# A change to a kernel

A Trainium2 kernel in raw Bass. Each change is traced through the code before it is run; then its result is given, and at the end why.

## The inputs

From the reference program:

~~~python
kernel_name = 'mk_cond_seq_d1_seqx_r2_9217c8'
~~~

The reference program's inputs, by name, type and shape:

~~~text
x: float32 [2, 2048, 576]
cond_1152: float32 [2, 576]
L0_cond_g1: float32 [1]
L0_cond_g2: float32 [1]
L0_cond_qkv_w: float32 [1728, 576]
L0_cond_qkv_b: float32 [1728]
L0_cond_qg: float32 [1]
L0_cond_kg: float32 [1]
L0_cond_proj_w: float32 [576, 576]
L0_cond_proj_b: float32 [576]
L0_cond_fc1_w: float32 [2304, 576]
L0_cond_fc1_b: float32 [2304]
L0_cond_fc2_w: float32 [576, 2304]
L0_cond_fc2_b: float32 [576]
L0_cond_ada_w: float32 [3456, 576]
L0_cond_ada_b: float32 [3456]
~~~

## The kernel

This version passes the check below. Parts that the changes do not touch are left out, as marked.

~~~python
from contextlib import ExitStack
import concourse.bass as bass
import numpy as np
from concourse import mybir
F32 = mybir.dt.float32
F32R = mybir.dt.float32r
ACT = mybir.ActivationFunctionType
ALU = mybir.AluOpType
AX = mybir.AxisListType
P = 128
B, N, D = 2, 2048, 576
H, HD = 16, 36
F = 4 * D
KF = D // P
TL = D - KF * P
KC = KF + 1
DP = KC * P
BLK = 512
NIT = N // BLK
TPB = BLK // P
NT = N // P
FC = F // P
PAIRS = H // 2
PW = 3 * 2 * HD
QK = 2 * 2 * HD
SW = PW + 4
PKW = 3 * HD + 2
PKS = 112
VW = 64 + HD + 1
EPS = 1e-12
MAX_FREE = 60.0
SHIFT_MSA, SCALE_MSA, GATE_MSA, SHIFT_MLP, SCALE_MLP, GATE_MLP = range(6)
def wait(eng, sem, value):
    if isinstance(value, int) and value <= 0:
        return
    eng.wait_ge(sem, value)
def iterate(eng, count, body):
    body(0, True, False)
    with eng.Fori(1, count - 1) as it:
        body(it, False, False)
    body(count - 1, False, True)
def passes(k, w_hi, w_lo, a_hi, a_lo):
    return ((w_hi, a_hi), (w_lo, a_hi), (w_hi, a_lo)) if k < KF else ((w_hi, a_hi), (w_lo, a_hi))
def low(eng, hi, lo, full, k):
    if k < KF:
        return eng.tensor_tensor(lo[:, k], full, f32(hi[:, k]), ALU.subtract)
    return eng.tensor_tensor(hi[TL:P, k], full[TL:P], f32(hi[TL:P, k]), ALU.subtract)
def lows(eng, hi, lo, full):
    eng.tensor_tensor(lo, full[:, 0:KF], f32(hi[:, 0:KF]), ALU.subtract)
# ... lines 50 to 56 stand in the diff
    with ExitStack() as ctx:
        ps = ctx.enter_context(nc.psum_tensor("ps", [P, 8, 512], F32))
        def sb(stack, name, shape, dt=F32):
            return stack.enter_context(nc.sbuf_tensor(name, shape, dt))
        ident = sb(ctx, "ident", [P, P])
        ones = sb(ctx, "ones", [P, P], F32R)
        mod = sb(ctx, "mod", [P, 6, KC, B])
        gate_b = sb(ctx, "gate_b", [P, 2, KC, B])
        gain = sb(ctx, "gain", [P, 4])
        qscale = sb(ctx, "qscale", [P, 1])
        bound = sb(ctx, "bound", [P, 1])
        unbounded = sb(ctx, "unbounded", [P, 1], mybir.dt.int32)
# ... lines 69 to 94 stand in the diff
        bias = sb(st, "bias", [P, NP * PIECE])
        xb = sb(st, "xb", [P, 2, KC, BLK])
        tmp = sb(st, "tmp", [P, KC, BLK])
        rb = sb(st, "rb", [P, BLK])
        h_hi = sb(st, "h_hi", [P, 2, KC, BLK], F32R)
        h_lo = sb(st, "h_lo", [P, 2, KF, BLK], F32R)
        stage = sb(st, "stage", [P, 2, PAIRS, SW])
# ... lines 102 to 117 stand in the diff
        qkv_mm, evac_done, sqt_done, red_done = sem("qkv_mm"), sem("evac_done"), sem("sqt_done"), sem("red_done")
# ... lines 119 to 146 stand in the diff
                            sp.wait_ge(xr_done, B * it + r + 1)
# ... lines 148 to 160 stand in the diff
            def _(pool):
                pool.memset(ident[:], 0.0).then_inc(setup, 1)
# ... lines 163 to 218 stand in the diff
                    wait(act, red_done, tt)
                    act.activation(sqb[:], stage[:, t % 2, :, 0:QK], ACT.Square).then_inc(sqt_done, 1)
                    act.wait_ge(red_done, tt + 1)
                    act.activation(rt[:], ssb[:], ACT.Sqrt).then_inc(rt_done, 1)
# ... lines 223 to 241 stand in the diff
            def _(dve):
                dve.memset(ones32[:], 1.0).then_inc(ones_done, 1)
                dve.wait_ge(ones_done, 1)
                dve.tensor_copy(ones[:], ones32[:]).then_inc(ones_done, 1)
                dve.wait_ge(c_exp, 1)
                dve.tensor_scalar(c_e[:], c_e[:], 1.0, None, ALU.add).then_inc(c_one, 1)
                dve.wait_ge(c_one, 1)
# ... lines 249 to 255 stand in the diff
                dve.wait_ge(gain_a, 1)
                dve.tensor_scalar(bound[:], qscale[:], -1.0, qscale[:, 0:1], ALU.mult, ALU.max).then_inc(gain_c, 1)
                dve.wait_ge(gain_c, 1)
# ... lines 259 to 285 stand in the diff
                    dve.wait_ge(t_max, tt + 1)
                    dve.reciprocal(rt[:], rt[:]).then_inc(t_rec, 1)
                    dve.wait_ge(t_rec, tt + 1)
                    dve.tensor_scalar(rt[:, :, 0:2], rt[:, :, 0:2], qscale[:, 0:1], None, ALU.mult).then_inc(t_scl, 1)
                    dve.wait_ge(t_scl, tt + 1)
# ... lines 291 to 324 stand in the diff
                    dve.tensor_tensor(gate_b[:, j], mod[:, g], b_t[:].unsqueeze(2).to_broadcast([P, KC, B]),
# ... lines 326 to 340 stand in the diff
                    for k in range(KC):
                        for part in (h_hi, h_lo)[:2 if k < KF else 1]:
# ... lines 343 to 359 stand in the diff
                                for q in (2 * h, 2 * h + 1):
# ... lines 361 to 377 stand in the diff
        def sem(name):
            return ctx.enter_context(nc.semaphore("b_" + name))
        pair = sb(st, "pair", [P, B, NT, SW])
        kT = sb(st, "kT", [PKW, B, 2, N], F32R)
        qT = sb(st, "qT", [PKW, 2, 2, BLK], F32R)
        vp = sb(st, "vp", [P, B, NT, VW])
        prob = sb(st, "prob", [P, 4, 2 * BLK])
        qpack = sb(st, "qpack", [P, TPB, 2, PKS], F32R)
        kpack = sb(st, "kpack", [P, TPB, 2, PKS], F32R)
        osb = sb(st, "osb", [VW, BLK])
        rl = sb(st, "rl", [P, TPB, 2])
        ofin = sb(st, "ofin", [P, 2, TPB, 2, HD])
        w2_raw = sb(st, "w2_raw", [P, 2, D])
        cst = sb(st, "cst", [P, TPB, 2, 2])
        mx_hi = sb(st, "mx_hi", [P, 1], F32R)
        mx = sb(st, "mx", [P, 4])
        pair_ld = [sem(f"pair_ld{j}") for j in range(B)]
        w2_ld = [sem(f"w2_ld{j}") for j in range(2)]
        vzero, cst_done, rows_done = sem("vzero"), sem("cst_done"), sem("rows_done")
        q_hi, q_pack, k_hi, k_pack = sem("q_hi"), sem("q_pack"), sem("k_hi"), sem("k_pack")
        tp, qT_done, kT_done, v_done = sem("tp"), sem("qT_done"), sem("kT_done"), sem("v_done")
        s_mm, exp_done, pv_mm = sem("s_mm"), sem("exp_done"), sem("pv_mm")
        o_evac, ot_mm, rl_done, o_fin = sem("o_evac"), sem("ot_mm"), sem("rl_done"), sem("o_fin")
        o_dma = [sem(f"o_dma{j}") for j in range(2)]
        w2hi_done, w2lo_done = sem("w2hi_done"), sem("w2lo_done")
        TP, OT = ps[0:PKW, 6, :], ps[:, 7, :].rearrange("p (t c) -> p t c", t=TPB)
# ... lines 404 to 407 left out
        kx = prob[0:HD, 0:2].rearrange("p a b -> p (a b)")
        qt_tile = prob[:, 2, 0:2 * HD]
        qx = osb[0:HD, 0:P]
        SC = ps[:, 0:4, :].rearrange("p a b -> p (a b)")
        QX = ps[0:2 * HD, 6, 0:P]
        def row_maxima_sync(sp):
# ... lines 414 to 416 left out
            def store(it, r):
                n = it + PAIRS * r
                sp.wait_ge(m_out, 2 * NT * n + 2 * NT)
                sp.dma_start(qkv_s[r * NT:(r + 1) * NT, :, bass.ds(SW * it + PW, SW - PW)]
                             .rearrange("t p c -> p t c"), pair[:, 0, :, PW:SW]).then_inc(m_st, 16)
# ... lines 422 to 428 left out
        def row_maxima_tensor(pe):
            for r in range(B):
                with pe.Fori(0, PAIRS) as it:
                    n = it + PAIRS * r
                    pe.wait_ge(m_ld, 16 * n + 16)
                    for h in range(2):
                        pe.wait_ge(m_max, NT * (2 * n + h) + 1)
                        for t in range(NT):
                            mm = pe.transpose(SC[0:2 * HD, t * P:(t + 1) * P], pair[:, 0, t, (2 + h) * HD:(4 + h) * HD], ident[:])
                        mm.then_inc(m_kt, 1)
                        with pe.Fori(0, NT) as qt:
                            j = NT * (2 * n + h) + qt
                            pe.wait_ge(m_q, j + 1)
                            pe.transpose(QX, qt_tile, ident[:]).then_inc(m_qt, 1)
# ... lines 443 to 445 left out
                            for b in range(4):
                                mm = pe.matmul(ps[:, b, :], qx, kx[:, b * BLK:(b + 1) * BLK], start=True, stop=True)
                            mm.then_inc(m_s, 1)
        def row_maxima_vector(dve):
            dve.memset(mx[:], 0.0).then_inc(m_max, 1)
            for r in range(B):
                with dve.Fori(0, PAIRS) as it:
                    n = it + PAIRS * r
                    for h in range(2):
                        dve.wait_ge(m_kt, 2 * n + h + 1)
                        dve.tensor_copy(kx, SC[0:HD]).then_inc(m_kx, 1)
                        with dve.Fori(0, NT) as qt:
# ... lines 458 to 461 left out
                            dve.tensor_copy(qx, QX[0:HD]).then_inc(m_qx, 1)
                            dve.wait_ge(m_s, j + 1)
                            dve.tensor_reduce(mx[:, 0:1], SC, AX.X, ALU.max).then_inc(m_max, 1)
                            dve.wait_ge(m_max, j + 2)
                            dve.tensor_scalar(mx[:, 1:2], mx[:, 0:1], -1.0, None, ALU.mult).then_inc(m_neg, 1)
# ... lines 467 to 470 left out
                            dve.tensor_tensor(mx[:, 3:4], mx[:, 1:2], f32(mx_hi[:]), ALU.subtract).then_inc(m_lo, 1)
# ... lines 472 to 730 left out
def proj_phase(nc, ctx, sb, ps, o_s, xT, wp, x1_s, ident, mod, gate_b):
    with ExitStack() as st:
        def sem(name):
            return ctx.enter_context(nc.semaphore("c_" + name))
        ob = sb(st, "ob", [P, B, TPB, DP])
        xb = sb(st, "cxb", [P, B, KC, BLK])
# ... lines 737 to 744 left out
        x_ld = [sem(f"x_ld{j}") for j in range(B)]
        whi_done, wlo_done = sem("whi_done"), sem("wlo_done")
# ... lines 747 to 848 left out
def mlp_phase(nc, ctx, sb, ps, x1_s, w1, outT, ones, mod, gate_b, gain, f1b_t, w2_hi, w2_lo):
    K_SQ, K_SS, K_REC, K_H = 3, 8, 9, 12
    with ExitStack() as st:
        def sem(name):
            return ctx.enter_context(nc.semaphore("d_" + name))
        x1 = sb(st, "x1", [P, B, KC, BLK])
        tmp = sb(st, "dtmp", [P, KC, BLK])
        rb = sb(st, "drb", [P, BLK])
        h_hi = sb(st, "dh_hi", [P, B, KC, BLK], F32R)
        h_lo = sb(st, "dh_lo", [P, B, KF, BLK], F32R)
# ... lines 859 to 866 left out
        x_ld = [sem(f"x_ld{j}") for j in range(B)]
        w1_ld = [sem(f"w1_ld{j}") for j in range(2)]
        w1hi_done, w1lo_done = sem("w1hi_done"), sem("w1lo_done")
        sq_done, sqhi_done, sqlo_done, ss_done = sem("sq_done"), sem("sqhi_done"), sem("sqlo_done"), sem("ss_done")
        nrm_done, r_max, r_rec, r_done, xr_done = sem("nrm_done"), sem("r_max"), sem("r_rec"), sem("r_done"), sem("xr_done")
        aff_done, hhi_done, hlo_done = sem("aff_done"), sem("hhi_done"), sem("hlo_done")
# ... lines 873 to 876 left out
        RB = ps[:, 7, :]
        with nc.Block() as block:
# ... lines 879 to 912 left out
            def act_h(act, i, r, m):
                act.wait_ge(xr_done, KC * i + m + 1)
                act.activation(tmp[:, m], tmp[:, m], ACT.Identity, bias=mod[:, SHIFT_MLP, m, r:r + 1],
                               scale=mod[:, SCALE_MLP, m, r:r + 1]).then_inc(aff_done, 1)
# ... lines 917 to 919 left out
            def _(act):
# ... lines 921 to 931 left out
                def gelu(i, k, early):
# ... lines 933 to 939 left out
                    act.activation(a_hi[:, slot], ps[:, 5 + slot, :], ACT.Gelu_apprx_tanh,
                                   bias=f1b_t[:, k:k + 1]).then_inc(gelu_done, 1)
                def gates(i, r, early):
                    act.wait_ge(fc2_mm, FC * (i + 1))
                    for m in range(KC):
# ... lines 945 to 947 left out
                        act.activation(gated[:, (r + m) % 2], ps[:, m, :], ACT.Identity,
                                       bias=gate_b[:, 1, m, r:r + 1], scale=mod[:, GATE_MLP, m, r:r + 1]).then_inc(gate_done, 1)
                def body(it, first, last):
                    for r in range(B):
                        i = B * it + r
                        more = not (last and r == 1)
# ... lines 954 to 976 left out
            def _(dve):
# ... lines 978 to 980 left out
                def reciprocal(i, part):
                    half = slice(part * BLK // 2, (part + 1) * BLK // 2)
                    if part == 0:
                        dve.wait_ge(nrm_done, i + 1)
                        dve.tensor_scalar(rb[:], rb[:], EPS, None, ALU.max).then_inc(r_max, 1)
                        dve.wait_ge(r_max, i + 1)
                    dve.reciprocal(rb[:, half], rb[:, half]).then_inc(r_rec, 1)
                    if part == 1:
                        dve.wait_ge(r_rec, 2 * i + 2)
                        dve.tensor_scalar(rb[:], rb[:], float(D) ** 0.5, gain[:, 1:2], ALU.mult, ALU.mult).then_inc(r_done, 1)
                def normed(i, r, m):
                    if m == 0:
                        dve.wait_ge(r_done, i + 1)
                    dve.tensor_tensor(tmp[:, m], x1[:, r, m], rb[:], ALU.mult).then_inc(xr_done, 1)
                def h_low(i, r, m):
                    dve.wait_ge(hhi_done, KC * i + m + 1)
                    low(dve, h_hi[:, r], h_lo[:, r], tmp[:, m], m).then_inc(hlo_done, 1)
                def split_w1(slot, count):
                    dve.wait_ge(w1hi_done, count + 1)
                    dve.tensor_tensor(w1_lo[:, slot], w1_raw[:, slot], f32(w1_hi[:, slot]), ALU.subtract).then_inc(w1lo_done, 1)
# ... lines 1001 to 1010 left out
                def add_x1(i, r):
                    for m in range(KF):
                        dve.wait_ge(gate_done, KC * i + m + 1)
                        dve.tensor_tensor(x1[:, r, m], x1[:, r, m], gated[:, (r + m) % 2], ALU.add).then_inc(out_done, 1)
                    dve.wait_ge(gate_done, KC * (i + 1))
                    dve.tensor_copy(tail[:], gated[TL:P, r]).then_inc(tail_done, 1)
                    dve.tensor_tensor(x1[0:TL, r, KF], x1[0:TL, r, KF], gated[0:TL, r], ALU.add).then_inc(tail_done, 1)
                    dve.wait_ge(tail_done, 2 * i + 2)
                    dve.tensor_tensor(x1[0:TL, r, KF], x1[0:TL, r, KF], tail[:], ALU.add).then_inc(out_done, 1)
                def body(it, first, last):
                    for r in range(B):
                        i = B * it + r
                        more = not (last and r == 1)
                        for k in range(FC):
                            j, slot = FC * i + k, k % 2
                            dve.wait_ge(gelu_done, j + 1)
                            dve.tensor_tensor(a_lo[:, slot], act32[:, slot], f32(a_hi[:, slot]), ALU.subtract).then_inc(alo_done, 1)
# ... lines 1028 to 1043 left out
            def _(pe):
                def sum_squares(i, r):
                    pe.wait_ge(sqlo_done, KC * (i + 1))
                    wait(pe, nrm_done, i)
                    for k in range(KC):
                        for part in (h_hi, h_lo)[:2 if k < KF else 1]:
                            mm = pe.matmul(RB, ones[:], part[:, r, k], start=k == 0 and part is h_hi, stop=k == KF)
                    mm.then_inc(ss_done, 1)
                def fc1(i, r, k, early):
                    j, slot = FC * i + k, k % 2
                    if k == 0:
                        pe.wait_ge(hlo_done, KC * (i + 1))
# ... lines 1056 to 1058 left out
                    for c in range(KC):
                        for n, (w, a) in enumerate(passes(c, w1_hi, w1_lo, h_hi, h_lo)):
                            mm = pe.matmul(ps[:, 5 + slot, :], w[:, slot, c], a[:, r, c], start=c == 0 and n == 0,
                                           stop=c == KF and n == 1)
                    mm.then_inc(fc1_mm, 1)
                sum_squares(0, 0)
                fc1(0, 0, 0, True)
                def body(it, first, last):
                    for r in range(B):
                        i = B * it + r
                        more = not (last and r == 1)
                        for k in range(FC):
# ... lines 1071 to 1073 left out
                            elif more:
                                fc1(i + 1, 1 - r, 0, False)
                            if k == K_SS and more:
                                sum_squares(i + 1, 1 - r)
                            pe.wait_ge(alo_done, j + 1)
                            for m in range(KC):
                                if k == 0 and not (first and r == 0):
                                    pe.wait_ge(gate_done, KC * (i - 1) + m + 1)
                                parts = ((w2_hi, a_hi), (w2_lo, a_hi), (w2_hi, a_lo)) if m < KF else (
                                    (w2_hi, a_hi), (w2_hi, a_lo))
                                for n, (w, a) in enumerate(parts):
                                    mm = pe.matmul(ps[:, m, :], w[:, k, m * P:(m + 1) * P], a[:, slot],
                                                   start=k == 0 and n == 0, stop=k == FC - 1 and n == len(parts) - 1)
                            mm.then_inc(fc2_mm, 1)
                iterate(pe, NIT, body)
def columns(a):
    return np.concatenate([a, a[..., KF * P:]], axis=-1)
def rows(a):
    a = columns(a.swapaxes(0, -1)).swapaxes(0, -1)
    return np.ascontiguousarray(a.reshape((KC, P) + a.shape[1:]).swapaxes(0, 1))
def by_pair(a):
    return a.reshape((3, PAIRS, 2 * HD) + a.shape[1:]).swapaxes(0, 1).reshape(a.shape)
def kernel(x, cond_1152, L0_cond_g1, L0_cond_g2, L0_cond_qkv_w, L0_cond_qkv_b, L0_cond_qg, L0_cond_kg, L0_cond_proj_w,
           L0_cond_proj_b, L0_cond_fc1_w, L0_cond_fc1_b, L0_cond_fc2_w, L0_cond_fc2_b, L0_cond_ada_w, L0_cond_ada_b):
# ... lines 1098 to 1110 stand in the diff
        "wp": rows(columns(n(L0_cond_proj_w).T)),
        "pb": rows(n(L0_cond_proj_b)),
        "w1": np.ascontiguousarray(rows(n(L0_cond_fc1_w).T).reshape(P, KC, FC, P).transpose(2, 0, 1, 3)),
        "f1b": np.ascontiguousarray(n(L0_cond_fc1_b).reshape(FC, P).T),
        "w2": np.ascontiguousarray(n(L0_cond_fc2_w).T.reshape(FC, P, D).transpose(1, 0, 2)),
        "f2b": f2b,
        "g1": n(L0_cond_g1), "g2": n(L0_cond_g2), "qg": n(L0_cond_qg), "kg": n(L0_cond_kg),
    }
# ... lines 1119 to 1125 stand in the diff
~~~

## The check

Each version is built for the chip and then run in the instruction-level simulator with its race detector on. The run must end, and the outputs must be finite and agree with the reference within bounds. A version can fail by a data race, a semaphore race, a deadlock, NaN or inf, wrong values, a read of memory that it has not written, or a refusal by the build. The simulator fills memory that was never written with NaN and refuses most reads of bytes that still belong to an earlier tile.

## Change 1, to the kernel above

~~~diff
--- before.py
+++ after.py
@@ -50,7 +50,7 @@
     return low(eng, hi, lo, full[:, KF], KF)
 def f32(ap):
     return ap.bitcast(F32)
-def build(nc, xT, cT, ada, adab, wqkv, qkvb, wp, pb, w1, f1b, w2, f2b, gains, outT):
+def build(nc, xT, cT, ada, adan, adab, wqkv, qkvb, wp, pb, w1, f1b, w2, f2b, gains, outT):
     qkv_s = nc.dram_tensor("qkv_scratch", (B * NT, P, PAIRS * SW), F32, kind="Internal").ap()
     o_s = nc.dram_tensor("o_scratch", (B * NT, P, D), F32, kind="Internal").ap()
     x1_s = nc.dram_tensor("x1_scratch", (P, KC, B * N), F32, kind="Internal").ap()
@@ -69,26 +69,29 @@
         pb_t = sb(ctx, "pb_t", [P, KC])
         f2b_t = sb(ctx, "f2b_t", [P, KC])
         f1b_t = sb(ctx, "f1b_t", [P, FC])
-        qkv_phase(nc, ctx, sb, ps, xT, cT, ada, adab, wqkv, qkvb, pb, f1b, f2b, gains, qkv_s,
+        qkv_phase(nc, ctx, sb, ps, xT, cT, ada, adan, adab, wqkv, qkvb, pb, f1b, f2b, gains, qkv_s,
                   ident, ones, mod, gate_b, gain, qscale, bound, unbounded, pb_t, f2b_t, f1b_t)
         w2_hi = sb(ctx, "w2_hi", [P, FC, DP], F32R)
         w2_lo = sb(ctx, "w2_lo", [P, FC, KF * P], F32R)
         attention_phase(nc, ctx, sb, ps, qkv_s, o_s, w2, ident, unbounded, w2_hi, w2_lo)
         proj_phase(nc, ctx, sb, ps, o_s, xT, wp, x1_s, ident, mod, gate_b)
         mlp_phase(nc, ctx, sb, ps, x1_s, w1, outT, ones, mod, gate_b, gain, f1b_t, w2_hi, w2_lo)
-def qkv_phase(nc, ctx, sb, ps, xT, cT, ada, adab, wqkv, qkvb, pb, f1b, f2b, gains, qkv_s,
+def qkv_phase(nc, ctx, sb, ps, xT, cT, ada, adan, adab, wqkv, qkvb, pb, f1b, f2b, gains, qkv_s,
               ident, ones, mod, gate_b, gain, qscale, bound, unbounded, pb_t, f2b_t, f1b_t):
     PIECE = 2 * PW
     NP = PAIRS // 2
     with ExitStack() as st:
         def sem(name):
             return ctx.enter_context(nc.semaphore("a_" + name))
-        aw = sb(st, "aw", [P, 2, KC, DP])
+        aw = sb(st, "aw", [P, 2, KC * DP])
         adab_t = sb(st, "adab_t", [P, 6 * KC])
         c_t = sb(st, "c_t", [P, KC, B])
         c_e = sb(st, "c_e", [P, KC, B])
         c_s = sb(st, "c_s", [P, KC, B])
+        c_b = sb(st, "c_b", [P, B, D])
+        dots = sb(st, "dots", [P, B, KC])
         ones32 = sb(st, "ones32", [P, P])
+        warm = sb(st, "warm", [P, 1])
         w_raw = sb(st, "w_raw", [P, KC, PIECE])
         w_hi = sb(st, "w_hi", [P, KC, NP * PIECE], F32R)
         w_lo = sb(st, "w_lo", [P, KC, NP * PIECE], F32R)
@@ -102,16 +105,26 @@
         sqb = sb(st, "sqb", [P, PAIRS, QK])
         ssb = sb(st, "ssb", [P, PAIRS, 4])
         rt = sb(st, "rt", [P, PAIRS, 4])
+        aw01 = aw[:].rearrange("p s (k c) -> p s k c", k=KC)
+        awn = aw[:, 1, 0:KC * D].rearrange("p (m c) -> p m c", m=KC)
+        prod = w_raw[:].rearrange("p k c -> p (k c)")[:, 0:D]
+        raw = [w_raw[:],
+               stage[:].rearrange("p s a c -> p (s a c)")[:, 0:KC * PIECE].rearrange("p (k c) -> p k c", k=KC),
+               aw[:, 0, 0:KC * PIECE].rearrange("p (k c) -> p k c", k=KC), w_raw[:]]
         c_ld, small_ld, gain_ld, late_ld = sem("c_ld"), sem("small_ld"), sem("gain_ld"), sem("late_ld")
         aw_ld = [sem(f"aw_ld{j}") for j in range(2)]
-        w_ld, bias_ld = sem("w_ld"), sem("bias_ld")
+        w_ld = [sem(f"w_ld{j}") for j in range(NP)]
+        bias_ld, awn_ld = sem("bias_ld"), sem("awn_ld")
         x_ld = [sem(f"x_ld{j}") for j in range(2)]
         setup, ident_done, ones_done = sem("setup"), sem("ident_done"), sem("ones_done")
         c_exp, c_one, c_rec, c_silu = sem("c_exp"), sem("c_one"), sem("c_rec"), sem("c_silu")
+        cb_mm, cb_done = sem("cb_mm"), sem("cb_done")
         mod_mm, mod_add, mod_one, mod_done = sem("mod_mm"), sem("mod_add"), sem("mod_one"), sem("mod_done")
+        dot_done, modn_add, modn_one = sem("dot_done"), sem("modn_add"), sem("modn_one")
         gain_a, gain_c, gain_d = sem("gain_a"), sem("gain_c"), sem("gain_d")
         tanh_done = sem("tanh_done")
-        whi_done, wlo_done = sem("whi_done"), sem("wlo_done")
+        whi_done, wlo_done, wlo_last = sem("whi_done"), sem("wlo_done"), sem("wlo_last")
+        sq0_done, xr0_done, hhi0_done = sem("sq0_done"), sem("xr0_done"), sem("hhi0_done")
         sq_done, sqlo_done, ss_done, nrm_done = sem("sq_done"), sem("sqlo_done"), sem("ss_done"), sem("nrm_done")
         r_max, r_rec, r_done, xr_done = sem("r_max"), sem("r_rec"), sem("r_done"), sem("xr_done")
         aff_done, hhi_done, hlo_done = sem("aff_done"), sem("hhi_done"), sem("hlo_done")
@@ -119,28 +132,33 @@
         rt_done, t_max, t_rec, t_scl, scale_done = sem("rt_done"), sem("t_max"), sem("t_rec"), sem("t_scl"), sem("scale_done")
         st_dma = [sem(f"st_dma{j}") for j in range(2)]
         MODB, RB = ps[:, 5, :], ps[:, 4, :]
+        CT = MODB[:, P:2 * P].rearrange("p (b c) -> p b c", b=B)
         with nc.Block() as block:
             @block.sync
             def _(sp):
+                def load_w(q):
+                    sp.dma_start(raw[q], wqkv[:, :, q * PIECE:(q + 1) * PIECE]).then_inc(w_ld[q], 16)
                 sp.dma_start(c_t[:], cT).then_inc(c_ld, 16)
                 sp.dma_start(adab_t[:], adab).then_inc(small_ld, 16)
                 for s in range(2):
-                    sp.dma_start(aw[:, s], ada[:, s]).then_inc(aw_ld[s], 16)
-                    sp.dma_start(xb[:, s], xT[:, :, s * N:s * N + BLK]).then_inc(x_ld[s], 16)
+                    sp.dma_start(aw01[:, s], ada[:, s]).then_inc(aw_ld[s], 16)
+                sp.dma_start(xb[:, 0], xT[:, :, 0:BLK]).then_inc(x_ld[0], 16)
                 for j in range(4):
                     sp.dma_start(gain[:, j:j + 1], gains[j].partition_broadcast(P)).then_inc(gain_ld, 16)
-                for q in range(NP):
-                    if q >= 1:
-                        sp.wait_ge(whi_done, q)
-                        sp.wait_ge(wlo_done, q)
-                    sp.dma_start(w_raw[:], wqkv[:, :, q * PIECE:(q + 1) * PIECE]).then_inc(w_ld, 16)
+                load_w(0)
+                load_w(1)
+                sp.wait_ge(mod_mm, 1)
+                load_w(2)
+                sp.dma_start(xb[:, 1], xT[:, :, N:N + BLK]).then_inc(x_ld[1], 16)
                 sp.dma_start(bias[:], qkvb.partition_broadcast(P)).then_inc(bias_ld, 16)
+                sp.wait_ge(whi_done, 1)
+                sp.wait_ge(wlo_done, 1)
+                load_w(3)
+                sp.wait_ge(mod_mm, 1 + KC)
+                sp.dma_start(awn, adan[0]).then_inc(awn_ld, 16)
                 sp.dma_start(pb_t[:], pb).then_inc(late_ld, 16)
                 sp.dma_start(f2b_t[:], f2b).then_inc(late_ld, 16)
                 sp.dma_start(f1b_t[:], f1b).then_inc(late_ld, 16)
-                for s in range(2, 4):
-                    sp.wait_ge(mod_mm, s - 1)
-                    sp.dma_start(aw[:, s % 2], ada[:, s]).then_inc(aw_ld[s % 2], 16)
                 def body(it, first, last):
                     for r in range(B):
                         if not last:
@@ -148,13 +166,14 @@
                             sp.dma_start(xb[:, r], xT[:, :, bass.ds(r * N + BLK * it + BLK, BLK)]).then_inc(x_ld[r], 16)
                         for t in range(TPB):
                             tt = TPB * (B * it + r) + t
+                            if r == 1 and t == TPB - 1 and not last:
+                                sp.wait_ge(modn_add, B * it + B)
+                                sp.dma_start(awn, adan[bass.ds(it + 1, 1)].rearrange("a p m c -> (a p) m c")
+                                             ).then_inc(awn_ld, 16)
                             sp.wait_ge(scale_done, tt + 1)
                             sp.dma_start(qkv_s[bass.ds(r * NT + TPB * it + t, 1)].rearrange("a p c -> (a p) c"),
                                          stage[:, t % 2].rearrange("p a c -> p (a c)")).then_inc(st_dma[t % 2], 16)
                 iterate(sp, NIT, body)
-                for s in range(4, 6):
-                    sp.wait_ge(mod_mm, s - 1)
-                    sp.dma_start(aw[:, s % 2], ada[:, s]).then_inc(aw_ld[s % 2], 16)
                 for j in range(2):
                     sp.wait_ge(st_dma[j], 16 * B * N // P // 2)
             @block.gpsimd
@@ -163,56 +182,81 @@
                 pool.wait_ge(setup, 1)
                 pool.affine_select(out=ident[:], in_=ident[:], compare_op=ALU.not_equal, fill=1.0, base=0,
                                    pattern=[[-1, P]], channel_multiplier=1).then_inc(ident_done, 1)
+                for q in range(NP - 1):
+                    pool.wait_ge(whi_done, q + 1)
+                    cols = slice(q * PIECE, (q + 1) * PIECE)
+                    pool.tensor_tensor(w_lo[:, :, cols], raw[q], f32(w_hi[:, :, cols]), ALU.subtract).then_inc(wlo_done, 1)
+            def norm_act(act, i):
+                act.wait_ge(ss_done, i + 1)
+                wait(act, xr_done, i)
+                act.activation(rb[:], RB, ACT.Sqrt).then_inc(nrm_done, 1)
+            def affine(act, r, m):
+                act.activation(tmp[:, m], tmp[:, m], ACT.Identity, bias=mod[:, SHIFT_MSA, m, r:r + 1],
+                               scale=mod[:, SCALE_MSA, m, r:r + 1]).then_inc(aff_done, 1)
             def prep_act(act, i, r, part):
                 if part == 0:
                     act.wait_ge(x_ld[r], 16 * (i // B + 1) if isinstance(i, int) else 8 * (i - r) + 16)
-                    wait(act, hlo_done, i)
+                    act.wait_ge(hlo_done, i)
                     act.activation(tmp[:], xb[:, r], ACT.Square).then_inc(sq_done, 1)
                     wait(act, qkv_mm, 2 * TPB * (i - 1))
                     act.activation(h_hi[:, r], xb[:, r], ACT.Square).then_inc(sq_done, 1)
                 elif part == 1:
-                    act.wait_ge(ss_done, i + 1)
-                    wait(act, xr_done, i)
-                    act.activation(rb[:], RB, ACT.Sqrt).then_inc(nrm_done, 1)
+                    norm_act(act, i)
+                elif part == 2:
+                    act.wait_ge(xr_done, i + 1)
+                    for m in range(KC):
+                        affine(act, r, m)
                 else:
-                    act.wait_ge(xr_done, i + 1)
-                    if part == 3:
-                        act.wait_ge(mod_one, 1)
-                    for m in range(KC):
-                        act.activation(tmp[:, m], tmp[:, m], ACT.Identity, bias=mod[:, SHIFT_MSA, m, r:r + 1],
-                                       scale=mod[:, SCALE_MSA, m, r:r + 1]).then_inc(aff_done, 1)
                     act.wait_ge(aff_done, KC * (i + 1))
                     act.activation(h_hi[:, r], tmp[:], ACT.Copy).then_inc(hhi_done, 1)
+            def reciprocal(dve, i):
+                dve.wait_ge(nrm_done, i + 1)
+                dve.tensor_scalar(rb[:], rb[:], EPS, None, ALU.max).then_inc(r_max, 1)
+                dve.wait_ge(r_max, i + 1)
+                dve.reciprocal(rb[:], rb[:]).then_inc(r_rec, 1)
+                dve.wait_ge(r_rec, i + 1)
+                dve.tensor_scalar(rb[:], rb[:], float(D) ** 0.5, gain[:, 0:1], ALU.mult, ALU.mult).then_inc(r_done, 1)
             def prep_dve(dve, i, r, part):
                 if part == 0:
-                    dve.wait_ge(sq_done, 2 * (i + 1))
+                    dve.wait_ge(sq_done, 2 * i)
                     lows(dve, h_hi[:, r], h_lo[:, r], tmp).then_inc(sqlo_done, 1)
                 elif part == 1:
-                    dve.wait_ge(nrm_done, i + 1)
-                    dve.tensor_scalar(rb[:], rb[:], EPS, None, ALU.max).then_inc(r_max, 1)
-                    dve.wait_ge(r_max, i + 1)
-                    dve.reciprocal(rb[:], rb[:]).then_inc(r_rec, 1)
-                    dve.wait_ge(r_rec, i + 1)
-                    dve.tensor_scalar(rb[:], rb[:], float(D) ** 0.5, gain[:, 0:1], ALU.mult,
-                                      ALU.mult).then_inc(r_done, 1)
+                    reciprocal(dve, i)
+                elif part == 2:
                     dve.wait_ge(r_done, i + 1)
                     dve.tensor_tensor(tmp[:], xb[:, r], rb[:].unsqueeze(1).to_broadcast([P, KC, BLK]),
                                       ALU.mult).then_inc(xr_done, 1)
                 else:
-                    dve.wait_ge(hhi_done, i + 1)
+                    dve.wait_ge(hhi_done, i)
                     lows(dve, h_hi[:, r], h_lo[:, r], tmp).then_inc(hlo_done, 1)
             @block.scalar
             def _(act):
+                def split_w(q):
+                    act.wait_ge(w_ld[q], 16)
+                    act.activation(w_hi[:, :, q * PIECE:(q + 1) * PIECE], raw[q], ACT.Copy).then_inc(whi_done, 1)
                 act.wait_ge(c_ld, 16)
                 act.activation(c_e[:], c_t[:], ACT.Exp, scale=-1.0).then_inc(c_exp, 1)
-                prep_act(act, 0, 0, 0)
-                for q in range(NP):
-                    act.wait_ge(w_ld, 16 * (q + 1))
-                    act.activation(w_hi[:, :, q * PIECE:(q + 1) * PIECE], w_raw[:], ACT.Copy).then_inc(whi_done, 1)
-                    if q == 0:
-                        prep_act(act, 0, 0, 1)
-                    if q == 1:
-                        prep_act(act, 0, 0, 3)
+                act.wait_ge(c_silu, 1)
+                act.activation(warm[:], c_e[:, 0, 0:1], ACT.Sqrt)
+                act.wait_ge(cb_mm, 1)
+                for b in range(B):
+                    act.activation(c_b[:, b, 0:KF * P], ps[:, 6 + b, :], ACT.Copy).then_inc(cb_done, 1)
+                act.activation(c_b[:, :, KF * P:D], CT, ACT.Copy).then_inc(cb_done, 1)
+                act.wait_ge(x_ld[0], 16)
+                for m in range(KC):
+                    act.activation(tmp[:, m], xb[:, 0, m], ACT.Square).then_inc(sq0_done, 1)
+                    act.activation(h_hi[:, 0, m], xb[:, 0, m], ACT.Square).then_inc(sq0_done, 1)
+                split_w(0)
+                norm_act(act, 0)
+                split_w(1)
+                for m in range(KC):
+                    act.wait_ge(xr0_done, m + 1) if m < KF else act.wait_ge(xr_done, 1)
+                    act.wait_ge(mod_one, m + 1)
+                    affine(act, 0, m)
+                    act.wait_ge(aff_done, m + 1)
+                    act.activation(h_hi[:, 0, m], tmp[:, m], ACT.Copy).then_inc(hhi0_done, 1)
+                split_w(2)
+                split_w(3)
                 def tile(i, t):
                     tt = TPB * i + t
                     act.wait_ge(evac_done, 2 * tt + 2)
@@ -223,19 +267,12 @@
                 def body(it, first, last):
                     for r in range(B):
                         i = B * it + r
-                        more = not (last and r == 1)
-                        if more:
-                            prep_act(act, i + 1, 1 - r, 0)
-                        tile(i, 0)
-                        if more:
-                            prep_act(act, i + 1, 1 - r, 1)
-                        tile(i, 1)
-                        if more:
-                            prep_act(act, i + 1, 1 - r, 2)
-                        tile(i, 2)
-                        tile(i, 3)
+                        for t in range(TPB):
+                            if not (last and r == 1):
+                                prep_act(act, i + 1, 1 - r, t)
+                            tile(i, t)
                 iterate(act, NIT, body)
-                act.wait_ge(mod_add, 2)
+                act.wait_ge(modn_add, 2 * NIT)
                 for g in (GATE_MSA, GATE_MLP):
                     act.activation(mod[:, g], mod[:, g], ACT.Tanh).then_inc(tanh_done, 1)
             @block.vector
@@ -249,7 +286,10 @@
                 dve.reciprocal(c_e[:], c_e[:]).then_inc(c_rec, 1)
                 dve.wait_ge(c_rec, 1)
                 dve.tensor_tensor(c_s[:], c_t[:], c_e[:], ALU.mult).then_inc(c_silu, 1)
-                prep_dve(dve, 0, 0, 0)
+                for m in range(KC):
+                    dve.wait_ge(sq0_done, 2 * m + 2)
+                    mm = low(dve, h_hi[:, 0], h_lo[:, 0], tmp[:, m], m)
+                mm.then_inc(sqlo_done, 1)
                 dve.wait_ge(gain_ld, 64)
                 dve.tensor_scalar(qscale[:], gain[:, 2:3], gain[:, 3:4], float(HD) ** 0.5, ALU.mult,
                                   ALU.mult).then_inc(gain_a, 1)
@@ -259,27 +299,29 @@
                 dve.tensor_scalar(bound[:], bound[:], MAX_FREE, None, ALU.is_gt).then_inc(gain_d, 1)
                 dve.wait_ge(gain_d, 1)
                 dve.tensor_copy(unbounded[:], bound[:])
+                reciprocal(dve, 0)
+                dve.wait_ge(r_done, 1)
+                dve.wait_ge(small_ld, 16)
+                MB = MODB[:, 0:2 * KC * B].rearrange("p (s m b) -> p s m b", s=2, b=B)
+                AB = adab_t[:].rearrange("p (s m) -> p s m", m=KC)
+                for m in range(KC):
+                    dve.tensor_tensor(tmp[:, m], xb[:, 0, m], rb[:], ALU.mult).then_inc(xr0_done if m < KF else xr_done, 1)
+                    dve.wait_ge(mod_mm, m + 2)
+                    dve.tensor_tensor(mod[:, 0:2, m], MB[:, :, m], AB[:, 0:2, m:m + 1].to_broadcast([P, 2, B]),
+                                      ALU.add).then_inc(mod_add, 1)
+                    dve.wait_ge(mod_add, m + 1)
+                    dve.tensor_scalar(mod[:, SCALE_MSA, m], mod[:, SCALE_MSA, m], 1.0, None, ALU.add).then_inc(mod_one, 1)
+                for m in range(KC):
+                    dve.wait_ge(hhi0_done, m + 1)
+                    mm = low(dve, h_hi[:, 0], h_lo[:, 0], tmp[:, m], m)
+                mm.then_inc(hlo_done, 1)
+                dve.wait_ge(wlo_done, 2)
                 dve.memset(stage[:, :, :, PW:SW], 0.0)
-                def modulation(lo, hi, n):
-                    dve.wait_ge(small_ld, 16)
-                    dve.wait_ge(mod_mm, hi)
-                    dve.tensor_tensor(mod[:, lo:hi].rearrange("p s m b -> p (s m) b"),
-                                      MODB[:, lo * KC * B:hi * KC * B].rearrange("p (s b) -> p s b", b=B),
-                                      adab_t[:, lo * KC:hi * KC].unsqueeze(2).to_broadcast([P, (hi - lo) * KC, B]),
-                                      ALU.add).then_inc(mod_add, 1)
-                    dve.wait_ge(mod_add, n)
-                    s = SCALE_MSA if n == 1 else SCALE_MLP
-                    dve.tensor_scalar(mod[:, s], mod[:, s], 1.0, None, ALU.add).then_inc(mod_one, 1)
-                for q in range(NP):
-                    dve.wait_ge(whi_done, q + 1)
-                    cols = slice(q * PIECE, (q + 1) * PIECE)
-                    dve.tensor_tensor(w_lo[:, :, cols], w_raw[:], f32(w_hi[:, :, cols]), ALU.subtract).then_inc(wlo_done, 1)
-                    if q == 0:
-                        prep_dve(dve, 0, 0, 1)
-                        modulation(0, 2, 1)
-                    if q == 1:
-                        prep_dve(dve, 0, 0, 2)
+                dve.wait_ge(whi_done, NP)
+                cols = slice((NP - 1) * PIECE, NP * PIECE)
+                dve.tensor_tensor(w_lo[:, :, cols], raw[NP - 1], f32(w_hi[:, :, cols]), ALU.subtract).then_inc(wlo_last, 1)
                 dve.wait_ge(bias_ld, 16)
+                dve.wait_ge(cb_done, 3)
                 def scale(tt, t):
                     dve.wait_ge(rt_done, tt + 1)
                     dve.tensor_scalar(rt[:], rt[:], EPS, None, ALU.max).then_inc(t_max, 1)
@@ -291,34 +333,51 @@
                     qk = stage[:, t % 2, :, 0:QK].rearrange("p a (h d) -> p a h d", d=HD)
                     dve.tensor_tensor(qk, qk, rt[:].unsqueeze(3).to_broadcast([P, PAIRS, 4, HD]),
                                       ALU.mult).then_inc(scale_done, 1)
-                def tile(it, i, r, t, first):
-                    tt = TPB * i + t
-                    for h in range(2):
-                        dve.wait_ge(qkv_mm, 2 * tt + h + 1)
-                        if not (first and r == 0 and t < 2):
-                            dve.wait_ge(st_dma[t % 2], 16 * (2 * i + t // 2))
-                        dve.tensor_tensor(stage[:, t % 2, 4 * h:4 * h + 4, 0:PW].rearrange("p (n a) c -> p n a c", a=2),
-                                          ps[:, 2 * h:2 * h + 2, 0:PIECE].rearrange("p n (a c) -> p n a c", a=2),
-                                          bias[:, 2 * h * PIECE:(2 * h + 2) * PIECE].rearrange("p (n a c) -> p n a c",
-                                                                                               n=2, a=2),
-                                          ALU.add).then_inc(evac_done, 1)
-                    if not (first and r == 0 and t == 0):
-                        scale(tt - 1, t + 1)
-                    dve.wait_ge(sqt_done, tt + 1)
-                    dve.tensor_reduce(ssb[:], sqb[:].rearrange("p a (h d) -> p a h d", d=HD), AX.X, ALU.add).then_inc(red_done, 1)
+                def evac(tt, i, t, h, early):
+                    dve.wait_ge(qkv_mm, 2 * tt + h + 1)
+                    if not early:
+                        dve.wait_ge(st_dma[t % 2], 16 * (2 * i + t // 2))
+                    dve.tensor_tensor(stage[:, t % 2, 4 * h:4 * h + 4, 0:PW].rearrange("p (n a) c -> p n a c", a=2),
+                                      ps[:, 2 * h:2 * h + 2, 0:PIECE].rearrange("p n (a c) -> p n a c", a=2),
+                                      bias[:, 2 * h * PIECE:(2 * h + 2) * PIECE].rearrange("p (n a c) -> p n a c",
+                                                                                           n=2, a=2),
+                                      ALU.add).then_inc(evac_done, 1)
+                def dot(it, i, r, m):
+                    if m == 0 and r == 0:
+                        dve.wait_ge(awn_ld, 16 * (it + 1))
+                    if m == 0:
+                        wait(dve, modn_add, i - 1)
+                    dve.tensor_tensor_reduce(prod, awn[:, m], c_b[:, r], 1.0, 0.0, ALU.mult, ALU.add,
+                                             dots[:, r, m:m + 1]).then_inc(dot_done, 1)
+                    if m == KC - 1:
+                        dve.wait_ge(dot_done, KC * (i + 1))
+                        out = mod[:, 2 + it, :, r] if isinstance(it, int) else (
+                            mod[:, bass.ds(it + 2, 1), :, r].rearrange("p a m -> p (a m)"))
+                        dve.tensor_tensor(out, dots[:, r], adab_t[:, bass.ds(KC * it + 2 * KC, KC)],
+                                          ALU.add).then_inc(modn_add, 1)
+                DOTS = ((0,), (), (1, 2), (3, 4))
                 def body(it, first, last):
                     for r in range(B):
                         i = B * it + r
                         more = not (last and r == 1)
-                        if more:
-                            prep_dve(dve, i + 1, 1 - r, 0)
                         for t in range(TPB):
-                            tile(it, i, r, t, first)
-                            if more and t in (1, 2):
+                            tt, early = TPB * i + t, first and r == 0 and t < 2
+                            evac(tt, i, t, 0, early)
+                            if not (first and r == 0 and t == 0):
+                                scale(tt - 1, t + 1)
+                            if more and t >= 1:
                                 prep_dve(dve, i + 1, 1 - r, t)
+                            evac(tt, i, t, 1, early)
+                            if more and t == 0:
+                                prep_dve(dve, i + 1, 1 - r, 0)
+                            dve.wait_ge(sqt_done, tt + 1)
+                            dve.tensor_reduce(ssb[:], sqb[:].rearrange("p a (h d) -> p a h d", d=HD), AX.X,
+                                              ALU.add).then_inc(red_done, 1)
+                            for m in DOTS[t]:
+                                dot(it, i, r, m)
                 iterate(dve, NIT, body)
                 scale(B * N // P - 1, 1)
-                modulation(2, 6, 2)
+                dve.tensor_scalar(mod[:, SCALE_MLP], mod[:, SCALE_MLP], 1.0, None, ALU.add).then_inc(modn_one, 1)
                 dve.wait_ge(late_ld, 48)
                 dve.wait_ge(tanh_done, 2)
                 for j, (g, b_t) in enumerate(((GATE_MSA, pb_t), (GATE_MLP, f2b_t))):
@@ -326,15 +385,13 @@
                                       ALU.mult).then_inc(mod_done, 1)
             @block.tensor
             def _(pe):
-                def modulate(s):
-                    pe.wait_ge(aw_ld[s % 2], 16 * (s // 2 + 1))
-                    for m in range(KC):
-                        col = (s * KC + m) * B
-                        for k in range(KC):
-                            rows = slice(0, P if k < KF else TL)
-                            mm = pe.matmul(MODB[:, col:col + B], aw[rows, s % 2, k, m * P:(m + 1) * P], c_s[rows, k],
-                                           start=k == 0, stop=k == KC - 1)
-                    mm.then_inc(mod_mm, 1)
+                def modulate(s, m):
+                    col = (s * KC + m) * B
+                    for k in range(KC):
+                        rows = slice(0, P if k < KF else TL)
+                        mm = pe.matmul(MODB[:, col:col + B], aw01[rows, s, k, m * P:(m + 1) * P], c_s[rows, k],
+                                       start=k == 0, stop=k == KC - 1)
+                    return mm
                 def sum_squares(i, r):
                     pe.wait_ge(sqlo_done, i + 1)
                     wait(pe, nrm_done, i)
@@ -343,17 +400,33 @@
                             mm = pe.matmul(RB, ones[:], part[:, r, k], start=k == 0 and part is h_hi, stop=k == KF)
                     mm.then_inc(ss_done, 1)
                 pe.wait_ge(c_silu, 1)
-                modulate(0)
-                pe.wait_ge(ones_done, 2)
-                sum_squares(0, 0)
-                modulate(1)
-                def tile(i, r, t, first):
+                pe.wait_ge(ident_done, 1)
+                for b in range(B):
+                    for k in range(KC):
+                        rows = slice(0, P if k < KF else TL)
+                        out = ps[:, 6 + b, k * P:(k + 1) * P] if k < KF else CT[:, b]
+                        mm = pe.matmul(out, c_s[rows, k, b:b + 1].to_broadcast([P if k < KF else TL, P]),
+                                       ident[rows, rows], start=True, stop=True)
+                mm.then_inc(cb_mm, 1)
+                pe.wait_ge(aw_ld[0], 16)
+                for m in range(KC):
+                    mm = modulate(0, m)
+                mm.then_inc(mod_mm, 1)
+                pe.wait_ge(aw_ld[1], 16)
+                for m in range(KC):
+                    if m == 1:
+                        pe.wait_ge(ones_done, 2)
+                        sum_squares(0, 0)
+                    modulate(1, m).then_inc(mod_mm, 1)
+                def tile(i, r, t, first, last):
                     tt = TPB * i + t
                     cols = slice(t * P, (t + 1) * P)
                     for h in range(2):
                         if first and r == 0 and t == 0:
-                            pe.wait_ge(wlo_done, 2 * h + 2)
-                        if not (first and r == 0 and t == 0):
+                            pe.wait_ge(wlo_done, h + 2)
+                            if h == 1:
+                                pe.wait_ge(wlo_last, 1)
+                        else:
                             pe.wait_ge(evac_done, 2 * tt + h - 1)
                         for k in range(KC):
                             for n, (w, a) in enumerate(passes(k, w_hi, w_lo, h_hi, h_lo)):
@@ -361,17 +434,15 @@
                                     mm = pe.matmul(ps[:, q, 0:PIECE], a[:, r, k, cols], w[:, k, q * PIECE:(q + 1) * PIECE],
                                                    start=k == 0 and n == 0, stop=k == KF and n == 1)
                         mm.then_inc(qkv_mm, 1)
+                        if t == 1 and h == 0 and not (last and r == 1):
+                            sum_squares(i + 1, 1 - r)
                 def body(it, first, last):
                     for r in range(B):
                         i = B * it + r
                         pe.wait_ge(hlo_done, i + 1)
                         for t in range(TPB):
-                            tile(i, r, t, first)
-                            if t == 0 and not (last and r == 1):
-                                sum_squares(i + 1, 1 - r)
+                            tile(i, r, t, first, last)
                 iterate(pe, NIT, body)
-                for s in range(2, 6):
-                    modulate(s)
 def attention_phase(nc, ctx, sb, ps, qkv_s, o_s, w2, ident, unbounded, w2_hi, w2_lo):
     C = NIT
     with ExitStack() as st:
@@ -1098,13 +1169,14 @@
     import concourse.bacc as bacc
     from concourse.bass_utils import run_bass_kernel_spmd
     n = np.asarray
-    ada = columns(n(L0_cond_ada_w).reshape(6, D, D).transpose(2, 0, 1))
+    ada = n(L0_cond_ada_w).reshape(6, D, D)
     f2b = rows(n(L0_cond_fc2_b))
     f2b[TL:, KF] = 0
     arrays = {
         "xT": rows(n(x).reshape(B * N, D).T),
         "cT": rows(n(cond_1152).T),
-        "ada": np.ascontiguousarray(rows(ada).swapaxes(1, 2)),
+        "ada": np.ascontiguousarray(rows(columns(ada[:2].transpose(2, 0, 1))).swapaxes(1, 2)).reshape(P, 2, KC, DP),
+        "adan": np.stack([rows(a) for a in ada[2:]]),
         "adab": np.ascontiguousarray(rows(n(L0_cond_ada_b).reshape(6, D).T).swapaxes(1, 2).reshape(P, 6 * KC)),
         "wqkv": rows(by_pair(n(L0_cond_qkv_w)).T),
         "qkvb": np.ascontiguousarray(by_pair(n(L0_cond_qkv_b))),
@@ -1119,7 +1191,7 @@
     nc = bacc.Bacc("TRN2", target_bir_lowering=False, num_devices=1)
     ap = {k: nc.dram_tensor(k, a.shape, F32, kind="ExternalInput").ap() for k, a in arrays.items()}
     outT = nc.dram_tensor("outT", (P, KC, B * N), F32, kind="ExternalOutput").ap()
-    build(nc, ap["xT"], ap["cT"], ap["ada"], ap["adab"], ap["wqkv"], ap["qkvb"], ap["wp"], ap["pb"], ap["w1"], ap["f1b"],
+    build(nc, ap["xT"], ap["cT"], ap["ada"], ap["adan"], ap["adab"], ap["wqkv"], ap["qkvb"], ap["wp"], ap["pb"], ap["w1"], ap["f1b"],
           ap["w2"], ap["f2b"], [ap["g1"], ap["g2"], ap["qg"], ap["kg"]], outT)
     out = run_bass_kernel_spmd(nc, [arrays], core_ids=[0]).results[0]["outT"]
     return np.ascontiguousarray(out.transpose(1, 0, 2).reshape(DP, B * N)[:D].T).reshape(B, N, D)
~~~

### Trace

1. Hunks in order.
- `build`/`qkv_phase` gain `adan`; `aw` is flattened to [P,2,3200]; `c_b`, `dots`, `warm` are added.
- `raw[0..3]` alias `w_raw`, `stage`, `aw` slot 0, `w_raw`; `awn` aliases `aw` slot 1; `prod` aliases `w_raw`; `w_ld` is split per piece.
- `CT` is placed in bank 5, columns 128..255, beside `MODB`.
- SP: new load order and a per-iteration `awn` reload. Pool: `w_lo` for q=0..2.
- ACT: `c_b` copies, per-chunk prologue, one prep part per tile.
- DVE: per-chunk prologue and modulation, `dot`, evacuation split around `scale`.
- PE: broadcast matmuls into banks 5, 6, 7; modulation per chunk; `sum_squares` moved to t=1, h=0.
- Host: `ada` is cut to two groups, and `adan` holds the other four.

2. Space. In bytes per partition: `w_raw` 8640, `w_hi`+`w_lo` 69120, `bias` 6912, `xb` 20480, `tmp` 10240, `rb` 2048, `h_hi` 20480, `h_lo` 16384, `stage` 14080, `sqb` 4608, `aw` 25600, three 512-byte squares 1536, `c_b` 4608, and about 1000 for small tensors. That is about 205,700 against about 212,800. It fits by some 7 KiB.

3. Do the aliases overwrite live data? `raw[1]` needs 2160 floats of the 3520 in `stage`; DVE clears the stage pads only after `dve.wait_ge(wlo_done, 2)`, and Pool's second subtract itself follows `whi_done` 2. `raw[2]` is loaded after `mod_mm` 1, the end of `modulate(0, ·)`, the last reader of slot 0. `load_w(3)` follows `whi_done` 1 and `wlo_done` 1. `awn` uses 2880 of 3200 floats and is loaded after `mod_mm` 6. `prod` overwrites `w_raw` only after `whi_done` 4 and DVE's own last subtract. All aliases are covered.

4. Host layout. `rows(a)` for one group gives [P, 5, 576], output feature on the partition; the dot against `c_b[:, r]` gives one output per partition. `ada[:2].transpose(2,0,1)` becomes (P, 2, KC, DP) after `swapaxes`. `mod[:, 2+it]` takes groups 2..5 for NIT = 4. The values agree.

5. Broadcast matmuls. With stationary `c_s[rows,k,b:b+1]` repeated over 128 columns and `ident` moving, out[m,n] = c[n]. For k=4, K=64, 64 columns go to `CT[:, b]`. Banks 6 and 7 get all 512 columns before ACT reads them. PE waits for `ident_done`. No unwritten byte is read here.

6. Prologue counts. `sq0_done` takes 10 increments; DVE waits 2m+2. `xr0_done` takes 4 and `xr_done` 1. `aff_done` reaches 5, so later `KC * (i + 1)` holds. `sq_done` and `hhi_done` now begin at i=1, matching the waits `2 * i` and `i`. `h_hi[:,0]` is rewritten after `xr0_done`, which descends from `r_done`, `nrm_done` and `ss_done`, so PE has finished reading the squares. Counts are consistent.

7. Deadlock at i, t=0..1? ACT part 0 precedes ACT's tile 0; DVE evacuates both halves, then runs part 0, then waits for `sqt_done`. PE at t=1 issues h=0, increments `qkv_mm`, then waits for `sqlo_done` i+2, already due from DVE's t=0. ACT part 1 gets `ss_done`; DVE's `scale(tt-1)` needs the previous ACT tile, which comes earlier on ACT. Parts 2 and 3 follow in matching order. No cycle appears.

8. `awn` reload. At r=1, t=3 SP waits for `modn_add` 2·it+2, produced by DVE's m=4 dot in that same tile. DVE's next wait on a store of that tile is not until t=1 of the next block, after `scale` in t=0. First trip `modn_add` 2, middle (it=1) 4, last trip no load; `awn_ld` reaches 64. `dots[:, r]` reuse is held by `modn_add` i−1. At i=7 that wait is 6, which also covers group 4 before the final `mod[:, SCALE_MLP]` add.

9. Weights. PE's first h=0 waits for `wlo_done` 2 (pieces 0, 1), and h=1 for 3 plus `wlo_last`. No piece is read early.

10. Who shares bank 5 now? It holds `MODB` columns 0..19 and `CT` columns 128..255. ACT reads it in `act.activation(c_b[:, :, KF * P:D], CT, ACT.Copy).then_inc(cb_done, 1)` after `cb_mm` 1. PE after `cb_mm` waits only for `aw_ld[0]`, then `modulate(0, m)` writes bank 5, partitions 0..127. Does any PE wait name `cb_done`? None; only DVE waits for 3, before the main loop. `aw_ld[0]` depends on SP's initial loads, not on ACT. So a TensorE write and a ScalarE read of one bank and the same quadrants are unordered.

11. Same question for DVE. After `mod_mm` m+2 DVE reads `MB[:, :, m]` in bank 5. PE increments `mod_mm` to 2 after `modulate(1, 0)`, then runs `sum_squares` and, with no wait on `mod_add`, `modulate(1, 1)` to `modulate(1, 4)` into the same bank. For m=0 DVE may read columns 0, 1, 10, 11 while PE writes columns 12..19; for m=3, while PE writes the last chunk. The columns differ, so the values read are finished ones; the bank and quadrants do not differ. DVE reaches the read only after the normalisation chain, so in time PE may be done, but no semaphore says so.

12. Did the earlier form have this? It read `MODB` after `mod_mm` 2, both groups finished, and the next PE write to bank 5 came after the qkv tiles, which need `hlo_done` and hence `mod_one`. The removed structure carried that order. The Trainium skill on PSUM states that a TensorE write and another engine's access to one bank and quadrant collide even at disjoint columns, with wrong reads and an error, so byte separation does not close this.

13. Remaining places. Consecutive dots write `prod` without a wait between them, but both are on DVE and nothing reads `prod`. `warm` is only written. The Pool subtract has SBUF operands only.

14. Weighing. Counts, layouts, aliases and waits hold, so a hang, NaN or wrong arithmetic is not expected. What stands is bank 5: two pairs of accesses that nothing orders, first ACT's `CT` read against `modulate(0, ·)`, then DVE's modulation reads against `modulate(1, m+1)`. The forecast is a PSUM bank conflict reported as a data race; the doubt is whether the detector judges by bank or by bytes.

Verdict before the run: it fails with a data race (chance of passing: 38 in 100).

### Result

The version failed with a data race.

~~~text
PsumBankConflict: PSUM bank conflict (core 0): PE WRITE(ps) and the earlier Activation READ(ps) both use PSUM bank 5, partitions 0-31, and nothing orders them: the earlier instruction is Activation instruction #5 and engine PE is only synchronized with Activation instructions through #1.
Prior Instruction I-256 : ACT Activation out=[dt.float32@c_b_set+512:[[1152, 128], [576, 2], [1, 64]]] in=[dt.float32@ps_set+2688:[[4096, 128], [1, 128]], 0, 1, 0] func=ActivationFunctionType.Copy  update:S[a_cb_done]++1
Current Instruction I-1315 :  PE Matmult wait:S[a_aw_ld0]>=16 out=[dt.float32@ps_set+2560:[[4096, 128], [1, 2]]] in=[dt.float32@c_s_set:[[10, 128], [1, 2]], dt.float32@aw_set:[[6400, 128], [1, 128]]] start_tensor_calc=True stop_tensor_calc=False tile_size=(128, 128) tile_position=(0, 0) 
~~~

## Trying a fix

Step 10 found it: Activation instruction #5, I-256, reads `CT` in bank 5; PE's I-1315, waiting only for `a_aw_ld0` 16, starts `modulate(0, 0)` there. A repair needs PE to wait for `cb_done` 3, and step 11's DVE reads to wait for the last modulation write.

~~~diff
--- before.py
+++ after.py
@@ -307,5 +307,5 @@
                 for m in range(KC):
                     dve.tensor_tensor(tmp[:, m], xb[:, 0, m], rb[:], ALU.mult).then_inc(xr0_done if m < KF else xr_done, 1)
-                    dve.wait_ge(mod_mm, m + 2)
+                    dve.wait_ge(mod_mm, KC + 1)
                     dve.tensor_tensor(mod[:, 0:2, m], MB[:, :, m], AB[:, 0:2, m:m + 1].to_broadcast([P, 2, B]),
                                       ALU.add).then_inc(mod_add, 1)
@@ -409,4 +409,5 @@
                                        ident[rows, rows], start=True, stop=True)
                 mm.then_inc(cb_mm, 1)
+                pe.wait_ge(cb_done, 3)
                 pe.wait_ge(aw_ld[0], 16)
                 for m in range(KC):
~~~

`cb_done` 3 needs only `cb_mm`, so PE's wait closes no cycle. `mod_mm` reaches `KC + 1`, six, without any increment of `mod_add`, so DVE's wait is met too, and every write to bank 5 then precedes its reads. Space and counts stay as they were. The remaining risk is a fault that the first one hid, chiefly consecutive dots writing `prod` on DVE without a wait; in-order writes of one engine make that the lesser likelihood. Chance of passing: 77 in 100.

The patched version failed with a data race.

~~~text
RaceCondition: Single-core race (core 0)
WRITE(w_raw) without proper synchronization with prior op WRITE(w_raw) which is DVE instruction #65, but this WRITE is only synchronized with DVE instructions through #63.
Prior Instruction I-712 : DVE TENSOR_TENSOR_REDUCE out=[dt.float32@w_raw_set:[[2160, 128], [1, 576]], dt.float32@dots_set+1:[[10, 128], [1, 1]]] in=[dt.float32@aw_set+3776:[[6400, 128], [1, 576]], dt.float32@c_b_set:[[1152, 128], [1, 576]], 0, 1] isa_opcode=174 verify=True op_name=TENSOR_TENSOR_REDUCE rd1_en=True subdim=0 shape=CustomDveShape.TTSS imm2=0.0 row=1 perf_max=0 stateful=False 
[cut]
~~~

### A second try, on top of the first

The bank 5 conflict is gone; a second fault that it hid now shows. DVE instruction #65, I-712, is a dot with outputs in `w_raw` and at `dots_set+1`, so r = 0 and m = 1. The message is cut before the current instruction, but `DOTS[2]` is (1, 2), so the later writer is likely dot m = 2. Both write `prod`, the first 576 floats of `w_raw`, and DVE is synchronized with itself only through #63. Step 13 excused this because nothing reads `prod`; two DVE writes to the same bytes need order as well. Dots 3 and 4 repeat the slip. `dot` has to wait for the dots before it: `KC * i + m` of them. Placed there, one line serves every pair.

~~~diff
--- before.py
+++ after.py
@@ -348,4 +348,5 @@
                     if m == 0:
                         wait(dve, modn_add, i - 1)
+                    wait(dve, dot_done, KC * i + m)
                     dve.tensor_tensor_reduce(prod, awn[:, m], c_b[:, r], 1.0, 0.0, ALU.mult, ALU.add,
                                              dots[:, r, m:m + 1]).then_inc(dot_done, 1)
~~~

Each dot adds one to `dot_done`, in the order m = 0 to 4 within tile i, so exactly `KC * i + m` increments stand before dot m. All are DVE's own and earlier, so the wait cannot deadlock, and `wait` skips the zero at the first dot. No space changes. A third fault deeper in the loop, such as the `awn` reload or the final `mod` steps, remains possible; the recounted waits there hold, which makes passing the likelier outcome. Chance of passing: 85 in 100.

The patched version passed the check.

The patched version passed and was not run on a chip. It cures the bank 5 fault; the dot wait adds order to writes of `prod` that nothing reads, so that line only quiets the check. The DVE hunk, not tested alone, gives up chunk-by-chunk overlap; banks 0 to 3, idle until the first qkv tile, offer `CT` another place, untried, so the `cb_done` wait is one repair and not, as the first try says, what a repair needs. "every write to bank 5 then precedes its reads" is false: the `CT` read precedes the modulation writes.

## Why change 1 failed

The deciding rule, stated by the first message and by the Trainium skill on PSUM, is bank and quadrant, not address. Before the change bank 5 held the modulation sums alone in `qkv_phase`. On a chip an overlap raises `PSUM_COLLISION` and gives wrong reads, if the two meet in time. The second message, whose later instruction is cut, gives the check's other rule: two DVE writes to the same SBUF bytes must be ordered by a wait or an explicit drain. `prod` is new.

The trace in hindsight. Step 10 decided the first failure, naming the very pair and bank. The doubt of step 14, whether the detector judges by bank or by bytes, is settled: disjoint columns were refused. The second pair, in step 11, was never reported, since the first try ordered it together with the first pair; whether it fails alone is not run. Step 13 was wrong about `prod`: shared DVE order and the lack of a reader did not excuse the repeated writes in the check, and so step 14's claim that the waits hold fell too.

To carry over. When a change places a new PSUM region in a bank that already holds another result, or lets a reader start before all writes to its bank are done, check that each read and every other engine's access to that bank and quadrant are ordered by a wait, on either side, disjoint columns or not. Check also that repeated writes of one engine to an SBUF scratch tile are ordered by a wait, direct or through other waits, or an explicit drain, since the race detector can refuse them even where nothing reads the tile.
